# A change to a kernel

A Trainium2 kernel in raw Bass. Each change is traced through the code before it is run; then its result is given, and at the end why.

## The inputs

The reference program's inputs, by name, type and shape:

~~~text
x: float32 [16, 256, 512]
ctx_1024: float32 [16, 256, 256]
mask_BxS2_bf1: bool [16, 256]
L0_xattn_Wq: float32 [512, 2048]
L0_xattn_Wk: float32 [256, 1024]
L0_xattn_Wv: float32 [256, 1024]
L0_xattn_Wo: float32 [2048, 512]
L0_ffn_gate_w: float32 [32, 512]
L0_ffn_gate_bias: float32 [32]
L0_ffn_w1: float32 [32, 512, 256]
L0_ffn_w2: float32 [32, 256, 512]
L0_ffn_w3: float32 [32, 512, 256]
L0_ffn_shared_gate: float32 [512, 512]
L0_ffn_shared_up: float32 [512, 512]
L0_ffn_shared_down: float32 [512, 512]
~~~

## The kernel

This version passes the check below. Parts that the changes do not touch are left out, as marked.

~~~python
from contextlib import ExitStack
from itertools import groupby
import numpy as np
import concourse.bass as bass
import concourse.mybir as mybir
F32, F16, U32, U8 = mybir.dt.float32, mybir.dt.float16, mybir.dt.uint32, mybir.dt.uint8
ALU = mybir.AluOpType
ACT = mybir.ActivationFunctionType
AX = mybir.AxisListType
P = 128
B, T, D = 16, 256, 512
S, DC = 256, 256
HEADS, KV, HD = 16, 8, 128
PAIR = HEADS // KV
E, TOPK, GROUPS, TOPG = 32, 4, 4, 2
F, FS = 256, 512
ROUTE_SCALE = 2.0
CAP = 2 * (2 * 256 * TOPK // E)
N = B * T
EPG = E // GROUPS
TB, SB, KD, KC, FB, FSB = T // P, S // P, D // P, DC // P, F // P, FS // P
# ... lines 22 to 24 left out
W_S = 64.0
X_S = 64.0
# ... lines 27 to 30 left out
HE_S = 16.0
MASKED = 1e30
LN_EPS = 1e-5
SCORE_SCALE = 1.0 / float(np.sqrt(np.float32(HD)))
GLU = 1.0 / (W_S * X_S)
EY_S = HE_S * W_S / ROUTE_SCALE
PAIR_S = 16.0
EW = KD * 2 * F + FB * D
# ... lines 39 to 46 stand in the diff
    PIECES += [("d", _n - 1, t) for t in range(TB)] if _n else []
    PIECES += [("u", _n, f) for f in range(2, FSB)]
PIECES += [("d", len(LATE) - 1, t) for t in range(TB)]
EARLY = 24
RAMP = 18
# ... lines 52 to 58 stand in the diff
    def __init__(self, hi, lo):
        self.hi, self.lo = hi, lo
    def __getitem__(self, at):
        return Split(self.hi[at], self.lo[at])
class Own:
# ... lines 64 to 70 left out
def build(nc, x, ctx_t, mask, mask_cols, wq, wk, wv, wo, gate_t, gate_bias, w1, w2, w3,
          shared_gate, shared_up, shared_down, out):
    stack = ExitStack()
    with stack:
        def sbuf(name, shape, dt=F32):
            return stack.enter_context(nc.sbuf_tensor(name, [P] + list(shape), dt))
        def split(name, shape):
            both = sbuf(name, [2] + list(shape), F16)
            if len(shape) == 1:
                return Split(both[:, 0, :], both[:, 1, :])
            return Split(both[:, 0], both[:, 1])
        def signal(name):
            return stack.enter_context(nc.semaphore(name))
# ... lines 84 to 90 stand in the diff
        arena = sbuf("arena", [sum(2 * k * n for k, n in sizes)], F16)
        def carve():
            at = 0
            for k, n in sizes[:-3]:
# ... lines 95 to 102 left out
        sg_s = split("sg_s", [KD, FS])
        su_s = split("su_s", [KD, FS])
        sd_s = split("sd_s", [FSB, D])
        gate_s = split("gate_s", [KD, E])
        weight_in = [sbuf(f"weight_in{n}", [2048]) for n in range(2)]
        x_in = [sbuf(f"x_in{n}", [TB, D]) for n in range(2)]
        xn_half = sbuf("xn_half", [TB, 2, D], F16)
        xn_both = [sbuf(f"xn_both{n}", [2, KD, T], F16) for n in range(2)]
        xn_t = [Split(both[:, 0], both[:, 1]) for both in xn_both]
        ctx_in = sbuf("ctx_in", [KC, S])
        ctx_both = [sbuf(f"ctx_both{n}", [2, KC, S], F16) for n in range(2)]
# ... lines 114 to 118 left out
        q_t = split("q_t", [PAIR * T])
        k_both = sbuf("k_both", [2, S], F16)
# ... lines 121 to 129 left out
        o_t = split("o_t", [PAIR * T])
# ... lines 131 to 135 left out
        x1 = sbuf("x1", [TB, D])
        xn2_half = sbuf("xn2_half", [TB, 2, D], F16)
        xn2_both = sbuf("xn2_both", [2, KD, T], F16)
# ... lines 139 to 167 left out
        earlier = sbuf("earlier", [P], F16)
        ones = sbuf("ones", [P], F16)
# ... lines 170 to 178 left out
        ident_half = blank[:, :, :].rearrange("p e c -> p (e c)").bitcast(F16)
        expert_in = [arena[:, 2 * n * EW:2 * (n + 1) * EW].bitcast(F32) for n in range(AHEAD)]
        expert_w = [Split(arena[:, 2 * n * EW:(2 * n + 1) * EW], arena[:, (2 * n + 1) * EW:(2 * n + 2) * EW])
                    for n in range(AHEAD, AHEAD + HELD)]
        rows_in = [rows.bitcast(F16) for rows in (x_in[0][:, 0, :], x_in[0][:, 1, :], x_in[1][:, 0, :], x_in[1][:, 1, :])]
        rows_both = [both[:, :, :, :].rearrange("p h k t -> p (h k t)")[:, 0:2 * D].rearrange(
            "p (h k c) -> p h k c", h=2, k=KD) for both in xn_both]
# ... lines 186 to 191 left out
        expert_h_t = [Split(*(half[:, n * FB * P:(n + 1) * FB * P].rearrange("p (f c) -> p f c", f=FB)
                              for half in (q_t.hi, q_t.lo))) for n in range(2)]
        expert_y = [x1[:, t, :] for t in range(TB)] + [
            xn2_half[:, t, :, :].rearrange("p h d -> p (h d)").bitcast(F32) for t in range(TB)] + [
            both[:, :, :, :].rearrange("p h k t -> p (h k t)")[:, 2 * D:4 * D].bitcast(F32) for both in xn_both]
        def as_x2t(place):
            return place.rearrange("p (h k t) -> p h k t", h=2, k=KD)
        x2t_place = [as_x2t(weight_in[1][:, 0:1024].bitcast(F16)), as_x2t(weight_in[1][:, 1024:2048].bitcast(F16)),
                     xn2_both[:, :, :, :], as_x2t(xn_half[:, :, :, :].rearrange("p t h d -> p (t h d)"))]
        def x2t_both(z):
            return x2t_place[LATE.index(z)] if z in LATE[:4] else xn2_both[:, :, :, :]
# ... lines 203 to 207 left out
        pair_match = [one_hot[:, :, :, :].rearrange("p t k e -> p (t k e)").bitcast(F16)[:, n * P:(n + 1) * P]
                      for n in range(2)]
        pair_y = o_t
        scratch = picked[:, :, :, :].rearrange("p t k e -> p (t k e)")
        row_f, to_spare, hits = scratch[:, 0:E], scratch[:, E:2 * E], scratch[:, 2 * E:2 * E + 1]
        second_rows = scratch[:, 3 * E:3 * E + E // 2].bitcast(U32)
        shared_y = [[weight_in[0][:, (2 * n + t) * D:(2 * n + t + 1) * D] for t in range(TB)] for n in range(2)]
        ps_score = [bank("ps_score0"), bank("ps_score1")]
        ps_fill = [bank("ps_fill0"), bank("ps_fill1")]
        ps_head = bank("ps_head")
        ps_query = bank("ps_query")
# ... lines 219 to 225 stand in the diff
        in_ctx, in_mask, in_const, out_blank = (signal(n) for n in ("in_ctx", "in_mask", "in_const", "out_blank"))
        in_weight = [signal(f"in_weight{n}") for n in range(4)]
        xt_turned, x2t_turned, out_rows, out_xn2, in_table = (signal(n) for n in ("xt_turned", "x2t_turned", "out_rows", "out_xn2", "in_table"))
        turned = [signal(f"turned{n}") for n in range(PAIR)]
        scattered = [signal(f"scattered{n}") for n in range(2)]
# ... lines 231 to 237 stand in the diff
        pe_x2t, pe_gate, pe_rank, pe_up, pe_down = (
            signal(n) for n in ("pe_x2t", "pe_gate", "pe_rank", "pe_up", "pe_down"))
        pe_rows, pe_eup, pe_eht, pe_ey = (signal(n) for n in ("pe_rows", "pe_eup", "pe_eht", "pe_ey"))
        weight_hi, xn_hi, key_hi, query_hi, value_hi, head_hi, xn2_hi, ctx_hi, norm_hi = (
            signal(n) for n in ("weight_hi", "xn_hi", "key_hi", "query_hi", "value_hi", "head_hi", "xn2_hi", "ctx_hi",
                                "norm_hi"))
        glu_hi, eht_hi = signal("glu_hi"), signal("eht_hi")
        expert_hi = [signal(f"expert_hi{n}") for n in range(3)]
        weight_lo, xn_lo, key_lo, query_lo, value_lo, head_lo, xn2_lo, ctx_lo, norm_lo = (
            signal(n) for n in ("weight_lo", "xn_lo", "key_lo", "query_lo", "value_lo", "head_lo", "xn2_lo", "ctx_lo",
                                "norm_lo"))
        glu_lo, eht_lo = signal("glu_lo"), signal("eht_lo")
        expert_lo = [signal(f"expert_lo{n}") for n in range(3)]
        value_scaled, masked, maxed, exped, prob_scaled, last_scaled, last_lo = (
            signal(n) for n in ("value_scaled", "masked", "maxed", "exped", "prob_scaled", "last_scaled", "last_lo"))
        x_stats, x_rstd, x_normed = (signal(n) for n in ("x_stats", "x_rstd", "x_normed"))
        x1_done, x1_stats, x1_rstd, x1_normed = (signal(n) for n in ("x1_done", "x1_stats", "x1_rstd", "x1_normed"))
        gate_exp, used, weighed, placed, slotted = (
            signal(n) for n in ("gate_exp", "used", "weighed", "placed", "slotted"))
        ident_halved, last_copied, rows_copied = (signal(n) for n in ("ident_halved", "last_copied", "rows_copied"))
        tanhed, hid, shared_done, staged = (signal(n) for n in ("tanhed", "hid", "shared_done", "staged"))
        table_scaled, etanhed, ehid, scaled_y = (signal(n) for n in ("table_scaled", "etanhed", "ehid", "scaled_y"))
        dve_own, pool_own = signal("dve_own"), signal("pool_own")
        matched, pe_merged, pair_hi, pair_lo = (signal(n) for n in ("matched", "pe_merged", "pair_hi", "pair_lo"))
# ... lines 262 to 270 left out
        jobs = [by_columns("wk", wk_s, wk, KC, 0, 512, 0), by_columns("wq", wq_s, wq, KD, 0, 256, 1),
                by_columns("wv", wv_s, wv, KC, 0, 512, 2), by_columns("wq", wq_s, wq, KD, 1, 256, 3),
                by_columns("wq", wq_s, wq, KD, 2, 256, 0), by_rows("wo", wo_s, wo, PAIR, D, 0, 1),
                by_columns("wv", wv_s, wv, KC, 1, 512, 2), by_columns("wq", wq_s, wq, KD, 3, 256, 3),
                by_rows("wo", wo_s, wo, PAIR, D, 1, 0), by_columns("wk", wk_s, wk, KC, 1, 512, 1)]
        for c in range(2, KV):
            if c + 2 < KV:
                jobs.append(by_columns("wq", wq_s, wq, KD, c + 2, 256, len(jobs) % 4))
            jobs.append(by_rows("wo", wo_s, wo, PAIR, D, c, len(jobs) % 4))
        jobs += [("gate", gate_s, rows_of(gate_t), KD, E, 0)]
        jobs += [by_rows("sg", sg_s, shared_gate, 2, FS, n, (1, 2)[n]) for n in range(2)]
        jobs += [by_rows("su", su_s, shared_up, 2, FS, n, (3, 0)[n]) for n in range(2)]
        jobs += [by_rows("sd", sd_s, shared_down, 2, D, n, (2, 3)[n]) for n in range(2)]
# ... lines 284 to 294 left out
        def first(b, j):
# ... lines 296 to 300 left out
            if j == 7:
                return ("down", z, 0) if z < DEFER else None
            return {3: ("gate", z), 6: ("rank", z)}.get(j)
        def second(b, j):
# ... lines 305 to 310 left out
            if z >= DEFER:
                return None
            return ("up", z, j - 3) if j < 7 else ("down", z, 1)
        before = {}
        for bank_no, first_use in ((0, [("value", 0, 0, 1)]), (1, [("key", 0), ("value", 0, 0, 0)])):
            held = list(first_use)
            for i in range(TURNS):
                b, j = divmod(i, KV)
                filler = (second, first)[bank_no](b, j)
                if filler:
                    held.append(filler)
                if bank_no == 1 and i + 1 < TURNS:
                    held.append(("key", i + 1))
# ... lines 324 to 338 left out
        def ups(n, f):
            return FSB * (DEFER + n) + f
        def downs(n, t):
            return TB * (DEFER + n) + t
        def piece_emptied(k):
# ... lines 344 to 350 stand in the diff
        assert len(additions) == E + len(LATE) - 1
        adds_done, adds_before, total = {}, {}, 0
        for kind, together in groupby(additions, key=lambda what: (what[0], what[1] // 2 if what[0] == "x" else 0)):
            together = list(together)
# ... lines 355 to 359 left out
        def scaled_at(e):
            return e if e % 2 else e + 2
        def sync_program(sp):
# ... lines 363 to 371 left out
            def load_x(b):
# ... lines 373 to 378 left out
                sp.dma_start(x_in[b % 2][:, :, :], x[b * T:(b + 1) * T, :].rearrange("(t p) d -> p t d", p=P)).then_inc(
# ... lines 380 to 385 left out
            def load_mask(b):
                if b:
                    sp.wait_ge(masked, b)
                sp.dma_start(mask_in[:, :], mask[b:b + 1, :].broadcast_to([P, S])).then_inc(in_mask, 16)
            def store_rows(z, t):
                if z < DEFER:
# ... lines 392 to 394 left out
                r = z * T + t * P
                sp.dma_start(out[r:r + P, :], x1[:, t, :]).then_inc(out_rows, 16)
            def store_xn2(z):
                sp.wait_ge(xn2_lo, TB * (z + 1))
                sp.dma_start(xn2_rows[z * T:(z + 1) * T, :].rearrange("(t p) d -> p t d", p=P),
# ... lines 400 to 406 left out
            def turn_xn2(z, t):
                if z > DEFER + 2:
                    sp.wait_ge(pe_gate, z)
                    sp.wait_ge(out_x2t, 16 * (z - DEFER - 2))
                elif z:
                    sp.wait_ge(pe_up, FSB * min(z, DEFER))
                if z == DEFER:
                    sp.wait_ge(weight_lo, JOBS)
                sp.wait_ge(xn2_lo, TB * z + t + 1)
                sp.dma_start_transpose(x2t_both(z)[:, :, :, t * P:(t + 1) * P].rearrange("p h k c -> p (h k) c"),
                                       xn2_half[:, t, :, :].rearrange("p h d -> p (h d)")).then_inc(x2t_turned, 16)
            def keep_x2t(z):
                sp.wait_ge(x2t_turned, 16 * TB * (z + 1))
# ... lines 420 to 426 stand in the diff
            def turn_probs(i):
                for h in range(PAIR):
                    cells = slice(h * TB, (h + 1) * TB)
                    if i and h == 0:
# ... lines 431 to 439 left out
            def load_expert(e):
                w = expert_in[e % AHEAD]
                if e < AHEAD:
# ... lines 443 to 445 left out
                else:
                    sp.wait_ge(expert_lo[2], e - AHEAD + 1)
                sig = in_expert[e % AHEAD]
# ... lines 449 to 458 left out
            sp.dma_start(bias_row[:, :], gate_bias.broadcast_to([P, E])).then_inc(in_const, 16)
# ... lines 460 to 470 left out
            for i in range(TURNS):
# ... lines 472 to 478 left out
                if j == 7 and 0 < b <= DEFER:
# ... lines 480 to 487 left out
                if j == 1 and b > DEFER:
# ... lines 489 to 492 left out
                if j == 4 and b - 1 in LATE[4:]:
                    keep_x2t(b - 1)
                next_chunks(split_amid.get(i, ()))
                if j == 7 and 0 < b <= DEFER:
# ... lines 497 to 505 stand in the diff
        def pool_program(pool):
            own = Own(pool_own)
            def constants():
                pool.memset(ident[:, :], 0.0).then_inc(consts, 1)
# ... lines 510 to 558 left out
            def ctx_high(b):
# ... lines 560 to 562 left out
                pool.tensor_scalar(ctx_s[b % 2].hi, ctx_in[:, :, :], C_S, 1.0, ALU.mult, ALU.mult).then_inc(ctx_hi, 1)
# ... lines 564 to 583 left out
            def hidden_split(z, f):
# ... lines 585 to 587 left out
                pool.tensor_scalar(h_t.hi[:, f, :], hidden[:, :], 1.0, 1.0, ALU.mult, ALU.mult).then_inc(glu_hi, 1)
                pool.wait_ge(glu_hi, FSB * z + f + 1)
                pool.tensor_tensor(h_t.lo[:, f, :], hidden[:, :], h_t.hi[:, f, :], ALU.subtract).then_inc(glu_lo, 1)
            def late_split(k):
# ... lines 592 to 601 left out
                pool.tensor_scalar(both.hi[:, f, :], src[:, :], 1.0, 1.0, ALU.mult, ALU.mult).then_inc(glu_hi, 1)
                pool.wait_ge(glu_hi, u + 1)
                pool.tensor_tensor(both.lo[:, f, :], src[:, :], both.hi[:, f, :], ALU.subtract).then_inc(glu_lo, 1)
            def add_shared(n):
                for t in range(TB):
                    r = LATE[n] * T + t * P
                    pool.wait_ge(staged, TB * n + t + 1)
                    if t == 0:
                        pool.wait_ge(out_rows, 16 * TB * (LATE[n] + 1))
# ... lines 611 to 636 left out
            def add_rows(e):
                pool.wait_ge(scaled_y, scaled_at(e))
                pool.wait_ge(added, adds_before["x", e])
                if e % 2:
                    pool.wait_ge(matched, e // 2 + 1)
# ... lines 642 to 719 left out
        def act_program(act):
            def weight_high(n):
                act.wait_ge(in_weight[jobs[n][5]], 16 * (same_buffer(n).index(n) + 1))
                act.activation(jobs[n][1].hi, weight_buf(n), ACT.Copy, scale=W_S).then_inc(weight_hi, 1)
            def key_high(i):
# ... lines 725 to 727 left out
                act.activation(k_t.hi, ps_fill[1][:, 0:S], ACT.Copy, scale=1.0 / (W_S * C_S)).then_inc(key_hi, 1)
            def query_high(i):
# ... lines 730 to 732 left out
                act.activation(q_t.hi, ps_query[:, :], ACT.Copy, scale=1.0 / (W_S * X_S)).then_inc(query_hi, 1)
            def value_high(ps, b, half, s):
# ... lines 735 to 738 left out
                act.activation(v_s[b % 2].hi[:, s, half * 512:(half + 1) * 512], ps[:, :], ACT.Copy,
                               scale=value_scale[:, n:n + 1]).then_inc(value_hi, 1)
            def xn_high(b, t):
# ... lines 742 to 744 left out
                act.activation(xn_half[:, t, 0, :], xn_full(b)[:, t, :], ACT.Copy, scale=X_S).then_inc(xn_hi, 1)
            def xn2_high(z, t):
# ... lines 747 to 752 left out
                act.activation(xn2_half[:, t, 0, :], xn2_full[:, t, :], ACT.Copy, scale=X_S).then_inc(xn2_hi, 1)
            def last_copy(t):
                act.wait_ge(pe_x2t, t + 1)
                act.activation(x2t_both(B - 1)[:, :, :, t * P:(t + 1) * P], ps_last[t].rearrange(
                    "p (h k c) -> p h k c", h=2, k=KD), ACT.Copy, scale=1.0).then_inc(last_copied, 1)
            def store_last():
                z = B - 1
                act.dma_start(xn2_rows[z * T:(z + 1) * T, :].rearrange("(t p) d -> p t d", p=P),
                              xn2_half[:, :, :, :].rearrange("p t h d -> p t (h d)")).then_inc(out_xn2, 16)
                for t in range(TB):
                    r = z * T + t * P
                    act.dma_start(out[r:r + P, :], x1[:, t, :]).then_inc(out_rows, 16)
            def piece_high(k):
                kind, n, at = PIECES[k]
                if kind == "d":
                    return
                u, both = ups(n, at), late_h_t[n % 2]
                act.wait_ge(hid, u + 1)
                act.wait_ge(glu_lo, u)
                act.wait_ge(pe_down, downs(n - 1, 0))
# ... lines 773 to 779 stand in the diff
                    act.wait_ge(hid, u)
                    act.activation(tanh_g[:, :], ps[:, 0:T], ACT.Tanh, scale=0.5 * GLU).then_inc(tanhed, 1)
                    if k in NOT_BY_POOL:
                        piece_high(k)
                else:
# ... lines 785 to 787 left out
                    elif n > 2:
                        act.wait_ge(added, adds_done["s", n - 2])
                    act.activation(shared_y[n % 2][at], ps[:, :], ACT.Copy, scale=1.0 / (HS_S * W_S)).then_inc(staged, 1)
            def gate_exp_neg(ps, z):
                act.wait_ge(pe_gate, z + 1)
                act.activation(exp_neg[:, :, :], ps[:, 0:TB * E].rearrange("p (t e) -> p t e", e=E), ACT.Exp,
                               scale=-1.0 / (W_S * X_S)).then_inc(gate_exp, 1)
            def shared_tanh(ps, z, f):
# ... lines 796 to 798 left out
                act.activation(tanh_g[:, :], ps[:, 0:T], ACT.Tanh, scale=0.5 * GLU).then_inc(tanhed, 1)
            def filler(use, ps):
# ... lines 801 to 805 left out
                elif kind == "gate":
                    gate_exp_neg(ps, *at)
                elif kind == "up":
                    shared_tanh(ps, *at)
            def exps(i):
                for c in range(CELLS):
                    act.wait_ge(maxed, CELLS * i + c + 1)
                    act.activation(probs[:, c, :], probs[:, c, :], ACT.Exp, bias=neg_max[:, c:c + 1], scale=-1.0,
                                   accum_out=prob_sum[:, c:c + 1]).then_inc(exped, 1)
            def scale_last(i):
                act.wait_ge(prob_scaled, i + 1)
                c = CELLS - 1
                act.activation(probs[:, c, :], probs[:, c, :], ACT.Copy, scale=prob_scale[:, c:c + 1]).then_inc(
                    last_scaled, 1)
            def head_high(i):
# ... lines 821 to 823 left out
                act.activation(o_t.hi, ps_head[:, :], ACT.Copy, scale=1.0 / P_S).then_inc(head_hi, 1)
            def expert_high(e, part):
                if part == 0:
                    act.wait_ge(in_expert[e % AHEAD], 48 * (e // AHEAD + 1))
# ... lines 828 to 831 left out
                elif part == 2 and e >= HELD:
                    act.wait_ge(pe_ey, e - HELD + 1)
                at = slice(part * THIRD, (part + 1) * THIRD)
                act.activation(expert_w[e % HELD].hi[:, at], expert_in[e % AHEAD][:, at], ACT.Copy, scale=W_S).then_inc(
                    expert_hi[part], 1)
            def copy_rows(e):
# ... lines 838 to 840 left out
                act.activation(rows_both[e % 2], ps_rows.rearrange("p (h k c) -> p h k c", h=2, k=KD), ACT.Copy,
                               scale=1.0).then_inc(rows_copied, 1)
            def expert_tanh(e):
# ... lines 844 to 846 left out
                act.activation(expert_tanh_g, ps_score[e % 2][:, 0:F], ACT.Tanh, scale=0.5 * GLU).then_inc(etanhed, 1)
            def expert_ht_high(e):
                act.wait_ge(pe_eht, e + 1)
                if e >= 2:
                    act.wait_ge(pe_ey, e - 1)
                act.activation(expert_h_t[e % 2].hi, ps_head[:, 0:FB * P].rearrange("p (f c) -> p f c", f=FB), ACT.Copy,
                               scale=1.0).then_inc(eht_hi, 1)
            def scale_y(e):
                if e % 2:
                    act.wait_ge(pe_ey, e + 1)
                else:
                    act.wait_ge(pe_merged, e // 2 + 1)
                if e >= 6:
                    act.wait_ge(added, adds_done["x", e - 6])
# ... lines 861 to 871 stand in the diff
                xn_high(0, t)
            for n in (0, 1):
                weight_high(n)
            key_high(0)
# ... lines 876 to 879 left out
            for i in range(TURNS + 1):
# ... lines 881 to 886 left out
                if i == 0:
                    value_high(ps_fill[1], 0, 0, 0)
                if i < TURNS:
                    filler(first(b, j), ps_fill[1])
# ... lines 891 to 896 left out
                if i == 0:
                    value_high(ps_fill[0], 0, 0, 1)
# ... lines 899 to 903 left out
                if i < TURNS:
                    filler(second(b, j), ps_fill[0])
# ... lines 906 to 926 left out
            gate_exp_neg(ps_fill[1], z)
# ... lines 928 to 930 left out
                piece(k)
                expert_high(e, part)
            for k in range(14, EARLY - 1):
                piece(k)
# ... lines 935 to 941 stand in the diff
                    expert_high(e + HELD, 0)
# ... lines 943 to 949 stand in the diff
                    piece_high(BESIDE[e])
                if e + HELD < E:
                    expert_high(e + HELD, 1)
# ... lines 953 to 961 stand in the diff
                dve.wait_ge(weight_hi, n + 1)
                dve.scalar_tensor_tensor(jobs[n][1].lo, weight_buf(n), W_S, jobs[n][1].hi, ALU.mult,
                                         ALU.subtract).then_inc(weight_lo, 1)
            def bn_rows(which, src, t):
# ... lines 966 to 971 left out
            def x_stats_row(b, t):
                if b == 0:
                    dve.wait_ge(in_x[0] if t else in_first, 16)
                elif t == 0:
# ... lines 976 to 985 left out
            def residual(z, t):
# ... lines 987 to 989 left out
                dve.scalar_tensor_tensor(x1[:, t, :], ps_out[t][:, :], 1.0 / (V_S * W_S), x_in[z % 2][:, t, :], ALU.mult,
# ... lines 991 to 1003 left out
            def ctx_low(b):
                dve.wait_ge(ctx_hi, b + 1)
                dve.scalar_tensor_tensor(ctx_s[b % 2].lo, ctx_in[:, :, :], C_S, ctx_s[b % 2].hi, ALU.mult,
                                         ALU.subtract).then_inc(ctx_lo, 1)
            def key_low(i):
                dve.wait_ge(key_hi, i + 1)
                dve.scalar_tensor_tensor(k_t.lo, ps_fill[1][:, 0:S], 1.0 / (W_S * C_S), k_t.hi, ALU.mult,
                                         ALU.subtract).then_inc(key_lo, 1)
            def query_low(i):
                dve.wait_ge(query_hi, i + 1)
                dve.scalar_tensor_tensor(q_t.lo, ps_query[:, :], 1.0 / (W_S * X_S), q_t.hi, ALU.mult,
                                         ALU.subtract).then_inc(query_lo, 1)
            def value_low(ps, b, half, s):
                dve.wait_ge(value_hi, 4 * b + 2 * half + s + 1)
                n, cols = b * SB + s, slice(half * 512, (half + 1) * 512)
                dve.scalar_tensor_tensor(v_s[b % 2].lo[:, s, cols], ps[:, :], value_scale[:, n:n + 1],
                                         v_s[b % 2].hi[:, s, cols], ALU.mult, ALU.subtract).then_inc(value_lo, 1)
# ... lines 1021 to 1028 left out
            def shared_glu(ps, z, f):
                dve.wait_ge(tanhed, FSB * z + f + 1)
                dve.scalar_tensor_tensor(gated[:, :], tanh_g[:, :], 1.0, ps[:, 0:T], ALU.add, ALU.mult).then_inc(*own.up())
                dve.wait_ge(*own.now())
                if z or f:
                    dve.wait_ge(glu_lo, FSB * z + f)
                dve.scalar_tensor_tensor(hidden[:, :], gated[:, :], 0.5 * GLU * GLU * HS_S, ps[:, T:2 * T], ALU.mult,
                                         ALU.mult).then_inc(hid, 1)
            def piece(k):
# ... lines 1038 to 1044 stand in the diff
                dve.wait_ge(glu_lo, u - 1 if k else u)
                dve.scalar_tensor_tensor(late_hidden[f % 2][:, :], gated[:, :], 0.5 * GLU * GLU * HS_S, ps[:, T:2 * T],
                                         ALU.mult, ALU.mult).then_inc(hid, 1)
            def piece_rest(k):
                kind, n, f = PIECES[k]
                if kind == "d":
                    return
                both = late_h_t[n % 2]
                dve.wait_ge(glu_hi, ups(n, f) + 1)
                dve.scalar_tensor_tensor(both.lo[:, f, :], late_hidden[f % 2][:, :], 1.0, both.hi[:, f, :], ALU.mult,
                                         ALU.subtract).then_inc(glu_lo, 1)
# ... lines 1056 to 1059 left out
            def place(ps, z):
                dve.wait_ge(pe_rank, z + 1)
                dve.wait_ge(*own.now())
                dve.tensor_tensor(position[:, :, :], ps[:, 0:TB * E].rearrange("p (t e) -> p t e", e=E),
                                  taken[:, :].unsqueeze(1).broadcast_to([P, TB, E]), ALU.add).then_inc(*own.up())
                dve.wait_ge(*own.now())
                dve.tensor_tensor(taken[:, :], ps[:, TB * E:(TB + 1) * E], taken[:, :], ALU.add).then_inc(placed, 1)
            def filler(use, ps):
# ... lines 1068 to 1072 left out
                elif kind == "up":
                    shared_glu(ps, *at)
                elif kind == "rank":
                    place(ps, *at)
                elif kind == "down":
                    add_shared(ps, *at)
            def maxima(i):
# ... lines 1080 to 1085 left out
                for c in range(CELLS):
# ... lines 1087 to 1089 left out
                    dve.tensor_tensor_reduce(
                        out=probs[:, c, :], in0=ps_score[h][:, t * S:(t + 1) * S], in1=mask_add[b % 2][:, :],
                        scale=-SCORE_SCALE, scalar=3e38, op0=ALU.add, op1=ALU.min,
# ... lines 1093 to 1104 left out
            def head_low(i):
                dve.wait_ge(head_hi, i + 1)
                dve.scalar_tensor_tensor(o_t.lo, ps_head[:, :], 1.0 / P_S, o_t.hi, ALU.mult, ALU.subtract).then_inc(
# ... lines 1108 to 1144 left out
            def choose_5():
                dve.wait_ge(*own.now())
                dve.tensor_tensor(by_group, by_group, group_rank[:, :, :].rearrange("p t g -> p (t g)").unsqueeze(2)
                                  .broadcast_to([P, TB * GROUPS, EPG]), ALU.mult).then_inc(*own.up())
# ... lines 1149 to 1155 left out
            def choose_7():
# ... lines 1157 to 1159 left out
                for t in range(TB):
                    dve.tensor_tensor(one_hot[:, t, :, :], expert_no[:, :].unsqueeze(1).broadcast_to([P, TOPK, E]),
                                      chosen[:, t, :].unsqueeze(2).broadcast_to([P, TOPK, E]), ALU.is_equal).then_inc(
# ... lines 1163 to 1170 left out
            def pick(values):
                for t in range(TB):
                    dve.tensor_tensor(picked[:, t, :, :], one_hot[:, t, :, :],
                                      values[:, t, :].unsqueeze(1).broadcast_to([P, TOPK, E]), ALU.mult).then_inc(*own.up())
# ... lines 1175 to 1186 left out
            def choose_11(z):
# ... lines 1188 to 1190 left out
                dve.tensor_tensor(entry[z % 2][:, :, :, 1].bitcast(F32), weight[:, :, :],
                                  weight_inv[:, :].unsqueeze(2).broadcast_to([P, TB, TOPK]), ALU.mult).then_inc(weighed, 1)
# ... lines 1193 to 1200 left out
            def expert_low(e, part):
                dve.wait_ge(expert_hi[part], e + 1)
                at = slice(part * THIRD, (part + 1) * THIRD)
                dve.scalar_tensor_tensor(expert_w[e % HELD].lo[:, at], expert_in[e % AHEAD][:, at], W_S,
                                         expert_w[e % HELD].hi[:, at], ALU.mult, ALU.subtract).then_inc(
                    expert_lo[part], 1)
            def expert_glu(e):
# ... lines 1208 to 1212 left out
                if e:
                    dve.wait_ge(pe_eht, e)
                dve.scalar_tensor_tensor(expert_h, expert_gated, slot_weight[:, e:e + 1], ps[:, F:2 * F], ALU.mult,
                                         ALU.mult).then_inc(ehid, 1)
            def expert_ht_low(e):
                dve.wait_ge(eht_hi, e + 1)
                dve.scalar_tensor_tensor(expert_h_t[e % 2].lo, ps_head[:, 0:FB * P].rearrange("p (f c) -> p f c", f=FB),
# ... lines 1220 to 1226 stand in the diff
                dve.tensor_scalar(pair_match[m % 2], ps_head[:, FB * P:(FB + 1) * P], row_f[:, e + 1:e + 2], EY_S / PAIR_S,
                                  ALU.is_equal, ALU.mult).then_inc(*own.up())
                dve.wait_ge(*own.now())
                dve.reduce_sum(hits, pair_match[m % 2], AX.X).then_inc(*own.up())
                dve.wait_ge(*own.now())
                dve.scalar_tensor_tensor(second_rows[:, m:m + 1], hits, to_spare[:, e + 1:e + 2], row_f[:, e + 1:e + 2],
# ... lines 1233 to 1239 stand in the diff
                x_stats_row(0, t)
            x_norm(0)
            for t in range(TB):
                xn_rest(0, t)
# ... lines 1244 to 1254 left out
            for i in range(TURNS + 1):
# ... lines 1256 to 1287 left out
                if live:
                    prob_scales(i)
                    filler(first(b, j), ps_fill[1])
# ... lines 1291 to 1363 left out
            place(ps_fill[1], z)
# ... lines 1365 to 1367 left out
            piece_rest(10)
            for k, e, part in ((11, 0, 2), (14, 1, 0), (15, 1, 1), (16, 1, 2)):
# ... lines 1370 to 1372 left out
                piece_rest(k)
# ... lines 1374 to 1382 left out
            dve.tensor_copy(row_f, table[:, :, 0]).then_inc(table_scaled, 1)
            dve.wait_ge(table_scaled, 2)
            dve.tensor_scalar(to_spare, row_f, spare_row[:, 0:1], -PAIR_S / EY_S, ALU.subtract, ALU.mult).then_inc(
# ... lines 1386 to 1388 left out
            for e in range(E + 1):
# ... lines 1390 to 1392 left out
                    expert_low(e - 1 + HELD, 1)
                if e in BESIDE:
                    piece(BESIDE[e])
                if e + HELD < E:
# ... lines 1397 to 1408 stand in the diff
            def products(dst, pairs, start=True, stop=True):
                for n, (a, b) in enumerate(pairs):
                    pe.matmul(dst, a.hi, b.hi, start=start and n == 0, stop=False)
                    pe.matmul(dst, a.hi, b.lo, start=False, stop=False)
                    m = pe.matmul(dst, a.lo, b.hi, start=False, stop=stop and n == len(pairs) - 1)
                return m
            def transposes(ps, src, done):
                for k, columns in enumerate(src):
                    m = pe.transpose(ps[:, k * P:(k + 1) * P], columns, ident[:, :])
                m.then_inc(done, 1)
            def query(i, h):
# ... lines 1420 to 1426 left out
                m = products(ps_query[:, h * T:(h + 1) * T],
                             [(wq_s[:, k, n:n + HD], xn_t[b % 2][:, k, :]) for k in range(KD)])
                if h == PAIR - 1:
                    m.then_inc(pe_query, 1)
            def key(i):
# ... lines 1432 to 1436 left out
                products(ps_fill[1][:, 0:S], [(wk_s[:, k, g * HD:(g + 1) * HD], ctx_s[b % 2][:, k, :])
                                              for k in range(KC)]).then_inc(pe_key, 1)
            def value(ps, b, half, s):
                pe.wait_ge(ctx_lo, b + 1)
                pe.wait_ge(weight_lo, prepared["wv", half])
                products(ps[:, :], [(ctx_s[b % 2][:, k, s * P:(s + 1) * P], wv_s[:, k, half * 512:(half + 1) * 512])
                                    for k in range(KC)]).then_inc(pe_value, 1)
            def last_transposed(t):
                pe.wait_ge(xn2_lo, TB * (B - 1) + t + 1)
                for n in range(2 * KD):
                    h, k = divmod(n, KD)
# ... lines 1448 to 1454 left out
            def gate(ps, z):
# ... lines 1456 to 1458 left out
                for t in range(TB):
                    m = products(ps[:, t * E:(t + 1) * E],
                                 [(turned_rows[:, k, t * P:(t + 1) * P], gate_s[:, k, :]) for k in range(KD)])
# ... lines 1462 to 1471 left out
            def up(ps, z, f):
                x2t_ready(z)
                pe.wait_ge(weight_lo, prepared["su", 1])
                for n, w in enumerate((sg_s, su_s)):
                    m = products(ps[:, n * T:(n + 1) * T],
                                 [(w[:, k, f * P:(f + 1) * P], xn2_t[:, k, :]) for k in range(KD)])
                m.then_inc(pe_up, 1)
            def down(ps, z, t):
                pe.wait_ge(glu_lo, FSB * (z + 1))
                pe.wait_ge(weight_lo, prepared["sd", 1])
# ... lines 1482 to 1489 stand in the diff
                else:
                    pe.wait_ge(*emptied(before["end", 0]))
                if kind == "u":
                    if n >= 4:
                        pe.wait_ge(in_x2t[n - 4], 16)
                    else:
                        x2t_ready(LATE[n])
                    for m_, w in enumerate((sg_s, su_s)):
                        m = products(ps[:, m_ * T:(m_ + 1) * T],
                                     [(w[:, k_, at * P:(at + 1) * P], late_x2t(n)[:, k_, :]) for k_ in range(KD)])
                    m.then_inc(pe_up, 1)
                else:
                    pe.wait_ge(glu_lo, ups(n, FSB))
                    products(ps[:, :], [(late_h_t[n % 2][:, f, at * P:(at + 1) * P], sd_s[:, f, :])
                                        for f in range(FSB)]).then_inc(pe_down, 1)
            def filler(use, ps):
# ... lines 1506 to 1512 left out
                elif kind == "gate":
                    gate(ps, *at)
                elif kind == "rank":
                    rank(ps, *at)
                elif kind == "up":
                    up(ps, *at)
                elif kind == "down":
                    down(ps, *at)
            def scores(i):
# ... lines 1522 to 1525 left out
                for h in range(PAIR):
                    for t in range(TB):
                        c = h * T + t * P
                        m = products(ps_score[h][:, t * S:(t + 1) * S], [(q_t[:, c:c + P], k_t)])
                    m.then_inc(pe_score, 1)
            def attend(i):
# ... lines 1532 to 1535 left out
                for h in range(PAIR):
                    pe.wait_ge(turned[h], 16 * (i + 1))
                    cells = slice(h * TB, (h + 1) * TB)
                    m = products(ps_head[:, h * T:(h + 1) * T].rearrange("p (c t) -> p c t", c=TB),
                                 [(v_s[b % 2][:, s, g * HD:(g + 1) * HD], p_t[s][:, cells, :]) for s in range(SB)])
                m.then_inc(pe_head, 1)
            def project(i):
# ... lines 1543 to 1547 left out
                for t in range(TB):
                    m = products(ps_out[t][:, :], [(o_t[:, h * T + t * P:h * T + (t + 1) * P], wo_s[:, g * PAIR + h, :])
                                                   for h in range(PAIR)], start=g == 0, stop=g == KV - 1)
                m.then_inc(pe_out, 1)
            def expert_rows(e):
                pe.wait_ge(gathered[e % 4], 16 * (e // 4 + 1))
                if e:
                    pe.wait_ge(rows_copied, e)
                else:
                    pe.wait_ge(placed, B)
                rows = rows_in[e % 4].rearrange("c (h p k) -> c h k p", h=2, k=KD)
                for n in range(2 * KD):
                    m = pe.transpose(ps_rows[:, n * P:(n + 1) * P], rows[:, n // KD, n % KD, :], ident_half)
                m.then_inc(pe_rows, 1)
            def expert_up(e):
# ... lines 1563 to 1569 left out
                w = Split(*(half[:, 0:2 * THIRD].rearrange("p (m k n) -> p k m n", m=2, k=KD)
                            for half in (expert_w[e % HELD].hi, expert_w[e % HELD].lo)))
                products(ps_score[e % 2][:, :].rearrange("p (m n) -> p m n", m=2),
                         [(rows_t[e % 2][:, k, :], w[:, k]) for k in range(KD)]).then_inc(pe_eup, 1)
            def expert_hidden(e):
# ... lines 1575 to 1588 stand in the diff
                pe.wait_ge(expert_lo[2], e + 1)
                if e < 2:
# ... lines 1591 to 1606 stand in the diff
                pe.matmul(ps_out[0][:, :], zeros[:, 0:P], zeros, start=True, stop=True)
            key(0)
            for h in range(PAIR):
                query(0, h)
            for i in range(TURNS + 1):
                b, j = divmod(i, KV)
                if i == 0:
                    filler(("value", 0, 0, 0), ps_fill[1])
                if i < TURNS:
                    scores(i)
                if i == 0:
                    filler(("value", 0, 0, 1), ps_fill[0])
                if i + 1 < TURNS:
                    query(i + 1, 0)
                if i < TURNS:
                    filler(first(b, j), ps_fill[1])
# ... lines 1623 to 1628 left out
                if i < TURNS:
                    filler(second(b, j), ps_fill[0])
# ... lines 1631 to 1645 left out
            gate(ps_fill[1], z)
            for k in range(7, 11):
                piece(k)
            pe.wait_ge(gate_exp, z + 1)
            rank(ps_fill[1], z)
            for k in range(11, EARLY - 1):
                piece(k)
# ... lines 1653 to 1671 stand in the diff
        block.scalar(act_program)
        block.vector(dve_program)
        block.tensor(pe_program)
def kernel(x, ctx_1024, mask_BxS2_bf1, L0_xattn_Wq, L0_xattn_Wk, L0_xattn_Wv, L0_xattn_Wo, L0_ffn_gate_w, L0_ffn_gate_bias,
# ... lines 1676 to 1679 left out
    arrays = {
        "x": np.asarray(x).reshape(N, D),
        "ctx_t": np.asarray(ctx_1024).reshape(B * S, DC).T,
        "mask": mask,
        "mask_cols": mask.reshape(B * SB, P).T,
        "wq": L0_xattn_Wq, "wk": L0_xattn_Wk, "wv": L0_xattn_Wv, "wo": L0_xattn_Wo,
        "gate_t": np.asarray(L0_ffn_gate_w).T,
# ... lines 1687 to 1690 left out
    arrays = {k: np.ascontiguousarray(a) for k, a in arrays.items()}
    nc = bacc.Bacc("TRN2", target_bir_lowering=False, num_devices=1)
    args = [nc.dram_tensor(k, a.shape, mybir.dt.from_np(a.dtype), kind="ExternalInput").ap() for k, a in arrays.items()]
    out = nc.dram_tensor("out_rows_dram", (N + 2 * CAP, D), F32, kind="ExternalOutput").ap()
    build(nc, *args, out)
    got = run_bass_kernel_spmd(nc, [arrays], core_ids=[0])
    return got.results[0]["out_rows_dram"][:N].reshape(B, T, D)
~~~

## The check

Each version is built for the chip and then run in the instruction-level simulator with its race detector on. The run must end, and the outputs must be finite and agree with the reference within bounds. A version can fail by a data race, a semaphore race, a deadlock, NaN or inf, wrong values, a read of memory that it has not written, or a refusal by the build. The simulator fills memory that was never written with NaN and refuses most reads of bytes that still belong to an earlier tile.

## Change 1, to the kernel above

~~~diff
--- before.py
+++ after.py
@@ -39,8 +39,9 @@
 THIRD = EW // 3
 AHEAD = 6
 HELD = 3
-DEFER = 9
-LATE = (9, 10, 14, 15, 11, 12, 13)
+DEFER = 8
+LATE = (8, 9, 14, 15, 10, 11, 12, 13)
+KEPT = len(LATE) - 4
 PIECES = []
 for _n in range(len(LATE)):
     PIECES += [("u", _n, f) for f in range(2)]
@@ -52,7 +53,7 @@
 NOT_BY_POOL = (10, 11, 14, 15, 16)
 BESIDE = {}
 for _e in range(E):
-    if _e % 8 != 7 and EARLY + len(BESIDE) < len(PIECES):
+    if EARLY + len(BESIDE) < len(PIECES):
         BESIDE[_e] = EARLY + len(BESIDE)
 assert EARLY + len(BESIDE) == len(PIECES)
 class Split:
@@ -84,7 +85,7 @@
         def bank(name):
             return stack.enter_context(nc.psum_tensor(name, [P, 512], F32))
         xn2_rows = nc.dram_tensor("xn2_rows", (N + CAP, 2 * D), F16, kind="Internal").ap()
-        x2t_kept = nc.dram_tensor("x2t_kept", (3, P, 2 * KD * T), F16, kind="Internal").ap()
+        x2t_kept = nc.dram_tensor("x2t_kept", (KEPT, P, 2 * KD * T), F16, kind="Internal").ap()
         slot_table = nc.dram_tensor("slot_table", (CAP * E, 2), U32, kind="Internal").ap()
         sizes = [(KC, KV * HD), (KC, KV * HD), (KD, HEADS * HD), (HEADS, D), (SB, KV * HD), (SB, KV * HD),
                  (CELLS, S), (CELLS, S), (CELLS, S)]
@@ -219,7 +220,10 @@
         ps_out = [bank("ps_out0"), bank("ps_out1")]
         ps_last = [ps[:, :].bitcast(F16) for ps in ps_score]
         ps_rows = ps_fill[1][:, :].bitcast(F16)
-        ps_piece = [ps_fill[0], ps_query]
+        def piece_bank(k):
+            return ps_query if k % 2 and k < EARLY else ps_fill[0]
+        def y_bank(e):
+            return ps_out[1] if e % 2 else (ps_out[0], ps_query)[e // 2 % 2]
         consts = signal("consts")
         in_x = [signal(f"in_x{n}") for n in range(2)]
         in_first = signal("in_first")
@@ -231,7 +235,7 @@
         gathered = [signal(f"gathered{n}") for n in range(4)]
         in_expert = [signal(f"in_expert{n}") for n in range(AHEAD)]
         out_x2t = signal("out_x2t")
-        in_x2t = [signal(f"in_x2t{n}") for n in range(3)]
+        in_x2t = [signal(f"in_x2t{n}") for n in range(KEPT)]
         added_first, added = signal("added_first"), signal("added")
         pe_key, pe_query, pe_value, pe_score, pe_head, pe_out = (
             signal(n) for n in ("pe_key", "pe_query", "pe_value", "pe_score", "pe_head", "pe_out"))
@@ -344,7 +348,8 @@
             kind, n, at = PIECES[k]
             return (hid, ups(n, at) + 1) if kind == "u" else (staged, TB * n + at + 1)
         additions = [("s", n) for n in range(1, 3)]
-        add_in = {e + e % 2: (n - 1, n) for n in (4, 6) for e, k in BESIDE.items() if PIECES[k] == ("d", n, TB - 1)}
+        add_in = {max(e + e % 2, 4): ns for ns in ((3,), (4, 5), (6, 7)) for e, k in BESIDE.items()
+                  if PIECES[k] == ("d", ns[-1], TB - 1)}
         for e in range(2, E + 1, 2):
             additions += [("s", n) for n in add_in.get(e, ())]
             additions += [("x", e - 1), ("x", e - 2)]
@@ -420,7 +425,7 @@
                 sp.dma_start(x2t_kept[z - LATE[4]], xn2_both[:, :, :, :].rearrange("p h k t -> p (h k t)")).then_inc(
                     out_x2t, 16)
             def load_x2t(n):
-                sp.wait_ge(out_x2t, 48)
+                sp.wait_ge(out_x2t, 16 * KEPT)
                 sp.wait_ge(pe_up, ups(n - 4, FSB))
                 sp.dma_start(x2t_place[n % 4].rearrange("p h k t -> p (h k t)"), x2t_kept[n - 4]).then_inc(
                     in_x2t[n - 4], 16)
@@ -497,9 +502,9 @@
                     store_rows(b - 1, 1)
             for e in range(E):
                 load_expert(e)
-                if AHEAD - 1 <= e < AHEAD + 2:
+                if AHEAD - 1 <= e < AHEAD - 1 + KEPT:
                     load_x2t(e - AHEAD + 5)
-            sp.wait_ge(out_x2t, 48)
+            sp.wait_ge(out_x2t, 16 * KEPT)
             sp.wait_ge(out_rows, 16 * TB * B)
             sp.wait_ge(out_xn2, 16 * B)
             sp.wait_ge(out_blank, 64)
@@ -773,7 +778,7 @@
                 act.activation(both.hi[:, at, :], late_hidden[at % 2][:, :], ACT.Copy, scale=1.0).then_inc(glu_hi, 1)
             def piece(k):
                 kind, n, at = PIECES[k]
-                ps = ps_piece[k % 2]
+                ps = piece_bank(k)
                 if kind == "u":
                     u = ups(n, at)
                     act.wait_ge(pe_up, u + 1)
@@ -861,11 +866,12 @@
                 elif e < 4:
                     act.wait_ge(out_rows, 16 * TB * B)
                     act.wait_ge(out_xn2, 16 * B)
-                act.activation(expert_y[e % 6], ps_out[e % 2][:, :], ACT.Copy, scale=1.0 / EY_S).then_inc(scaled_y, 1)
-                if e % 2:
-                    if e > 1:
-                        act.wait_ge(pe_merged, e // 2)
-                    act.activation(pair_y.hi, ps_out[1][:, :], ACT.Copy, scale=PAIR_S / EY_S).then_inc(pair_hi, 1)
+                act.activation(expert_y[e % 6], y_bank(e)[:, :], ACT.Copy, scale=1.0 / EY_S).then_inc(scaled_y, 1)
+            def pair_high(e):
+                act.wait_ge(pe_ey, e + 1)
+                if e > 1:
+                    act.wait_ge(pe_merged, e // 2)
+                act.activation(pair_y.hi, y_bank(e)[:, :], ACT.Copy, scale=PAIR_S / EY_S).then_inc(pair_hi, 1)
             act.wait_ge(consts, CONSTS)
             act.activation(prob_sum[:, 0:TB], minus_half[:, :], ACT.Exp)
             for t in range(TB):
@@ -935,7 +941,7 @@
             copy_rows(0)
             piece(EARLY - 1)
             copy_rows(1)
-            for e in range(E + 1):
+            for e in range(E + 2):
                 if e < E:
                     expert_tanh(e)
                 if e + HELD < E:
@@ -943,7 +949,7 @@
                 if e in BESIDE:
                     piece(BESIDE[e])
                 if e >= 2 and e % 2 == 0:
-                    scale_y(e - 1)
+                    pair_high(e - 1)
                 if e < E:
                     expert_ht_high(e)
                 if e in BESIDE:
@@ -953,9 +959,11 @@
                 if e + 2 < E:
                     copy_rows(e + 2)
                 if e >= 2 and e % 2 == 0:
-                    scale_y(e - 2)
+                    scale_y(e - 1)
                 if HELD <= e + 2 < E:
                     expert_high(e + 2, 2)
+                if e >= 3 and e % 2:
+                    scale_y(e - 3)
         def dve_program(dve):
             own = Own(dve_own)
             def weight_low(n):
@@ -1038,7 +1046,7 @@
                 kind, n, f = PIECES[k]
                 if kind == "d":
                     return
-                u, ps = ups(n, f), ps_piece[k % 2]
+                u, ps = ups(n, f), piece_bank(k)
                 dve.wait_ge(tanhed, u + 1)
                 dve.scalar_tensor_tensor(gated[:, :], tanh_g[:, :], 1.0, ps[:, 0:T], ALU.add, ALU.mult).then_inc(*own.up())
                 dve.wait_ge(*own.now())
@@ -1220,7 +1228,7 @@
                                          1.0, expert_h_t[e % 2].hi, ALU.mult, ALU.subtract).then_inc(eht_lo, 1)
             def match(e):
                 m = e // 2
-                dve.wait_ge(pe_eht, e + 1)
+                dve.wait_ge(pe_eht, e + 2)
                 dve.wait_ge(table_scaled, 3)
                 if m >= 2:
                     dve.wait_ge(pe_merged, m - 1)
@@ -1233,7 +1241,7 @@
                                          ALU.mult, ALU.add).then_inc(matched, 1)
             def pair_rest(e):
                 dve.wait_ge(pair_hi, e // 2 + 1)
-                dve.scalar_tensor_tensor(pair_y.lo, ps_out[1][:, :], PAIR_S / EY_S, pair_y.hi, ALU.mult,
+                dve.scalar_tensor_tensor(pair_y.lo, y_bank(e + 1)[:, :], PAIR_S / EY_S, pair_y.hi, ALU.mult,
                                          ALU.subtract).then_inc(pair_lo, 1)
             dve.wait_ge(consts, CONSTS)
             for t in range(TB):
@@ -1397,12 +1405,12 @@
                     expert_low(e + HELD, 0)
                 if e < E:
                     expert_ht_low(e)
+                if e in BESIDE:
+                    piece_rest(BESIDE[e])
                 if e >= 2 and e % 2 == 0:
                     pair_rest(e - 2)
-                if e in BESIDE:
-                    piece_rest(BESIDE[e])
-                if e < E and e % 2 == 0:
-                    match(e)
+                if e < E and e % 2:
+                    match(e - 1)
                 if HELD <= e + 1 < E:
                     expert_low(e + 1, 2)
         def pe_program(pe):
@@ -1482,8 +1490,10 @@
                 products(ps[:, :], [(h_t[:, f, t * P:(t + 1) * P], sd_s[:, f, :]) for f in range(FSB)]).then_inc(pe_down, 1)
             def piece(k):
                 kind, n, at = PIECES[k]
-                ps = ps_piece[k % 2]
-                if k >= 2:
+                ps = piece_bank(k)
+                if k > EARLY:
+                    pe.wait_ge(*piece_emptied(k - 1))
+                elif k >= 2:
                     pe.wait_ge(*piece_emptied(k - 2))
                 elif k == 1:
                     pe.wait_ge(query_lo, TURNS)
@@ -1575,14 +1585,14 @@
                 pe.wait_ge(ehid, e + 1)
                 if e:
                     pe.wait_ge(eht_lo, e)
-                    pe.wait_ge(matched, (e + 1) // 2)
+                    pe.wait_ge(matched, e // 2)
                 else:
                     pe.wait_ge(head_lo, TURNS)
                 cols = expert_h.rearrange("c (p f) -> c f p", f=FB)
                 columns = [cols[:, f, :] for f in range(FB)]
-                if e % 2 == 0:
+                if e % 2:
                     pe.wait_ge(table_scaled, 3)
-                    columns.append(row_f[:, e:e + 1].broadcast_to([P, P]))
+                    columns.append(row_f[:, e - 1:e].broadcast_to([P, P]))
                 transposes(ps_head, columns, pe_eht)
             def expert_down(e):
                 pe.wait_ge(eht_lo, e + 1)
@@ -1591,16 +1601,19 @@
                     pe.wait_ge(x1_done, TB * B)
                 elif e % 2:
                     pe.wait_ge(pair_lo, e // 2)
+                    pe.wait_ge(scaled_y, scaled_at(e - 2))
+                elif e == 2:
+                    pe.wait_ge(*piece_emptied(EARLY - 1))
                 else:
-                    pe.wait_ge(scaled_y, scaled_at(e - 2))
+                    pe.wait_ge(scaled_y, scaled_at(e - 4))
                 w = expert_w[e % HELD][:, 2 * THIRD:]
-                products(ps_out[e % 2][:, :], [(expert_h_t[e % 2][:, f, :], w[:, f * D:(f + 1) * D])
+                products(y_bank(e)[:, :], [(expert_h_t[e % 2][:, f, :], w[:, f * D:(f + 1) * D])
                                                for f in range(FB)], stop=e % 2 == 1).then_inc(pe_ey, 1)
             def merge(e):
                 pe.wait_ge(matched, e // 2 + 1)
                 pe.wait_ge(pair_lo, e // 2 + 1)
-                pe.matmul(ps_out[0][:, :], pair_match[e // 2 % 2], pair_y.hi, start=False, stop=False)
-                pe.matmul(ps_out[0][:, :], pair_match[e // 2 % 2], pair_y.lo, start=False, stop=True).then_inc(pe_merged, 1)
+                pe.matmul(y_bank(e)[:, :], pair_match[e // 2 % 2], pair_y.hi, start=False, stop=False)
+                pe.matmul(y_bank(e)[:, :], pair_match[e // 2 % 2], pair_y.lo, start=False, stop=True).then_inc(pe_merged, 1)
             pe.wait_ge(consts, CONSTS)
             zeros = xn2_half[:, 0, 0, :]
             for _ in range(RAMP):
@@ -1653,19 +1666,19 @@
             expert_rows(0)
             piece(EARLY - 1)
             expert_rows(1)
-            for e in range(E + 1):
+            for e in range(E + 2):
                 if e < E:
                     expert_up(e)
+                if e >= 3 and e % 2:
+                    merge(e - 3)
                 if e in BESIDE:
                     piece(BESIDE[e])
-                if e >= 1:
+                if 1 <= e <= E:
                     expert_down(e - 1)
+                if e + 2 < E:
+                    expert_rows(e + 2)
                 if e < E:
                     expert_hidden(e)
-                if e + 2 < E:
-                    expert_rows(e + 2)
-                if e >= 2 and e % 2 == 0:
-                    merge(e - 2)
         block = stack.enter_context(nc.Block())
         block.sync(sync_program)
         block.gpsimd(pool_program)
~~~

### Trace

1. The diff, in order.
 - Constants: DEFER 9→8, LATE gains an eighth entry, KEPT = 4.
 - BESIDE loses its `_e % 8 != 7` gap.
 - `x2t_kept` and `in_x2t` are sized by KEPT.
 - `ps_piece` becomes `piece_bank(k)`; `y_bank(e)` is new, over ps_out[0], ps_out[1] and ps_query.
 - `add_in` is rewritten.
 - `load_x2t` and the sync loop use KEPT.
 - ACT: `pair_high` is split out of `scale_y`, and the loop runs to E + 2.
 - DVE: `match` moves to odd turns, and `piece_rest` goes before `pair_rest`.
 - PE: `piece` waits, `expert_hidden`, `expert_down`, `merge` and the loop order.

2. Piece counts. Eight late blocks give FSB = 4 ups and TB = 2 downs each, so 48 pieces. EARLY = 24 leaves 24 for BESIDE, e = 0..23, and k = 24 + e. The order is u0,0 u0,1, u0,2 u0,3, then per n: u,u,d,d,u,u, then the last d,d. For n ≥ 1, k = 4+6(n-1) starts u,u, followed by d(n-1),0 d(n-1),1, u2, u3. Thus n=4 starts at 22: u4,0=22, u4,1=23, d3=24,25, u4,2=26, 27; n=5: 28,29, d4=30,31, 32,33; n=6: 34,35, d5=36,37, 38,39; n=7: 40,41, d6=42,43, 44,45; d7=46,47. The assert holds.

3. Additions. d3,1 = k 25, e=1, key max(2,4)=4; ns (4,5): d5,1 = 37, e=13, key 14; (6,7): d7,1 = 47, e=23, key 24. The assertion wants E + 7: additions has 2 for s1 and s2, then 3,4,5,6,7 makes 7, plus 32. It holds.

4. Does ACT's staging deadlock against those additions? `act.wait_ge(added, adds_done["s", n - 2])` precedes staging of n: n=5 (e=12) needs s3, queued at 4, before x3 and x2. Staging n=6 (k=42, e=18) needs s4, queued at 14, which needs staged through n=5 at e=13. n=7 (k=46, e=22) needs s5, also at 14, before x13 and x12. n=4 at k=30 (e=6) needs s2, queued first. `scale_y(e)` for e ≥ 6 waits `adds_done["x", e - 6]`. Turn 12 runs scale_y(11) needing x5, fine. Turn 18 piece needs s4 and s5; preceding x's up to 11 were scaled by turn 13. Pool order inside late_split is partly left out, yet no cycle is visible.

5. scaled_y numbering. ACT now issues scale_y(e-1) at even e and scale_y(e-3) at odd e: turn 2: y1; turn 3: y0; turn 4: y3; turn 5: y2; last: turn 32: y31, turn 33: y30. `scaled_at(odd e)` = e: y1→1, y3→3. `scaled_at(even)` = e+2: y0→2, y2→4. Matches.

6. Banks of y. Even e: e=0 ps_out0, e=2 ps_query, e=4 ps_out0. `expert_down(4)` waits scaled_at(0)=2, so y0 is evacuated after its merge. `expert_down(2)` waits `piece_emptied(EARLY - 1)`: k=23 uses ps_query (odd, < 24). Piece 23 is u4,1, so the wait is on hid ups(4,1)+1, after DVE's last read of that bank. e=6 into ps_query waits scaled_at(2)=4. For odd: expert_down(3) waits pair_lo 1 and scaled_at(1)=1; both readers of ps_out1 are covered. ACT's pair_high read precedes pair_lo through pair_hi.

7. Are ACT and DVE reading ps_out1 at once? ACT's scale_y(e-1) at even e reads y_bank(e-1) with `act.wait_ge(pe_ey, e + 1)`, while DVE's pair_rest reads the same bank after pair_hi. Formerly scale_y came first, then pair_hi, then DVE, so an order held. Now ACT issues pair_high(1), expert_ht_high(2), piece_high, expert_high(part 1), copy_rows(4), then scale_y(1), and nothing printed in scale_y for odd e waits on pair_lo. Lines 861 on show waits on `added`, out_rows and out_xn2 for small e; the lines between `if e >= 6` and `elif e < 4` are in full. For odd e ≥ 6, the wait is `added`.

8. Does an intermediate wait order it? ACT's copy_rows(e+2) waits on pe_rows e+3. PE at turn e: expert_up, piece, expert_down(e-1), expert_rows(e+2), expert_hidden(e). expert_down(e-1), with e-1 odd, waits pair_lo (e-1)//2, which is the previous pair. At turn 2, expert_down(1) has no pair_lo for pair 0. So copy_rows gives no ordering on pair_rest(0). ACT's expert_ht_high(2) needs pe_eht 3, thus ehid 3, which DVE issues at turn 2 before pair_rest. The piece's waits: piece_high at turn 2 waits hid, issued by DVE before, glu_lo u and pe_down. expert_high(e+HELD,1), part 1, has no wait in the printed lines; 828 to 831 are left out.

9. DVE order at even turn e: expert_glu, expert_low(.,1), piece, expert_low(.,0), expert_ht_low, piece_rest, pair_rest. ACT: pair_high, expert_ht_high, piece_high, expert_high(1), copy_rows, scale_y. DVE's piece_rest waits glu_hi from piece_high, and expert_ht_low waits eht_hi; then pair_rest starts, while ACT does expert_high(1) and copy_rows and then scale_y. An instruction in ACT reading [P,512] ps_out1 and DVE reading the same bank: no semaphore orders the two. Is this a fault for the check? The Trainium skill's PSUM page says two different engines on one bank and quadrant at once collide, reads against reads included. The check lists a data race, and a race detector may model only write conflicts, or bank conflicts in actual time.

10. Does the passing code itself hold such reads? Before: scale_y(e-1) read ps_out[1] then pair_high, then DVE; strictly ordered. Elsewhere, `key_high` then `key_low`, `value_high` then `value_low`, all wait the ACT read. In the passing `expert_ht_high` / `expert_ht_low` on ps_head: ACT reads columns 0:FB*P, DVE waits eht_hi. `match` reads ps_head with `dve.wait_ge(pe_eht, e + 1)` after expert_ht_low. So same-bank reads are serialised in printed places. In the new code match(e-1) at odd e follows expert_ht_low(e), which waited eht_hi; ACT's next ps_head read is expert_ht_high(e+1), needing pe_eht, whose hidden waits `matched`, e//2: e+1 even gives (e+1)//2, covering match(e-1). That closes.

11. Other orders. expert_hidden(odd e) waits matched e//2, i.e. earlier pairs; ps_head was last read by expert_ht_low(e-1), covered by eht_lo. merge(e-3) at odd e runs after expert_up(e): it waits matched (e-3)//2+1, made by DVE at turn e-2, and pair_lo made at turn e-1. pair_rest(e-1's pair) at turn e-1 needs pair_high(e-2): pe_ey e-1, from turn e-1. No cycle. merge(0) accumulates into ps_out0, left open since e=0; expert_down(2) opened ps_query, a different bank. row_f column e-1 is sent with match's e+1 comparison; both agree.

12. pieces beside. piece_bank(24..47) is ps_fill0; the wait for k > 24 is piece_emptied(k-1). Piece 24 waits k-2 = 22, the same bank; piece 23 was ps_query. ACT turn order: expert_tanh, piece; the DVE staging of a d piece is by ACT. expert_rows uses ps_fill1, separate. x2t: LATE[4:] = 10..13 index 0..3 through `z - LATE[4]`; load_x2t(4..7) run at e=5..8 of sync. place n%4=0..3; place 2 is xn2_both, loaded after ups(6-4) complete and after block 13's keep, 16*KEPT. place 3 is xn_half, for n=7 after pe_up of n=3. load_x2t(7) needs pe_up of ups(3,FSB), k=21, early. expert_in reloads queued afterwards do not cycle. expert_y[2..3] overlays xn2_half, not xn_half; expert_y[4..5] overlays xn_both. No clash.

13. Weighing. Deadlock, numbering, reuse and accumulation all close. What remains is steps 7 to 9: ACT's `scale_y(e - 1)` and DVE's `pair_rest(e - 2)` both read ps_out1 with only pair_hi behind them. Pair_high is ordered before pair_rest, but the later scale_y is ordered with nothing, and the ACT work in between, about two sizeable activations, makes overlap depend on timing. The riskiest bank access is therefore left without a closing line, and a PSUM bank conflict is the forecast.

Verdict before the run: it fails with a data race (chance of passing: 36 in 100).

### Result

The version failed with a data race.

~~~text
PsumBankConflict: PSUM bank conflict (core 0): DVE READ(ps_out1) and the earlier Activation READ(ps_out1) both use PSUM bank 7, partitions 0-31, and nothing orders them: the earlier instruction is Activation instruction #1295 and engine DVE is only synchronized with Activation instructions through #1292.
Prior Instruction I-7570 : ACT Activation wait:S[out_xn2]>=256 out=[dt.float32@x1_set+512:[[1024, 128], [1, 512]]] in=[dt.float32@ps_out1_set:[[512, 128], [1, 512]], 0, 0.001953125, 0] func=ActivationFunctionType.Copy  update:S[scaled_y]++1
Current Instruction I-13874 : DVE TensorScalarPtr wait:S[pair_hi]>=1 out=[dt.float16@o_t_set+512:[[1024, 128], [1, 512]]] in=[dt.float32@ps_out1_set:[[512, 128], [1, 512]], 0.03125, dt.float16@o_t_set:[[1024, 128], [1, 512]]] op0=AluOpType.mult reverse0=False op1=AluOpType.subtract reverse1=False apply_transpose=False is_tensor_scalar_addr=False is_scalar_tensor_tensor=True is_tensor_tensor_scan=False negate_second_output=False  update:S[pair_lo]++1
~~~

## Trying a fix

Steps 7 and 9 found it. Bank 7 is `ps_out1`; ACT #1295, scale 0.001953125 into `x1`, is `scale_y(1)`; DVE's read, scale 0.03125, is `pair_rest(0)`, synchronized only through #1292. Odd `scale_y` must wait for that pair's `pair_lo`.

~~~diff
--- before.py
+++ after.py
@@ -859,5 +859,5 @@
             def scale_y(e):
                 if e % 2:
-                    act.wait_ge(pe_ey, e + 1)
+                    act.wait_ge(pair_lo, e // 2 + 1)
                 else:
                     act.wait_ge(pe_merged, e // 2 + 1)
~~~

Count e // 2 + 1 is reached by `pair_rest(e - 1)`, so every odd `scale_y` reads after DVE, and through `pair_hi` after `pe_ey`. At turn 2 DVE needs only `pair_high`, `expert_ht_high` and `piece_high`, which ACT issues earlier; turn 32 also has its `pair_rest`. No wait cycle shows. The remaining risk is a second fault in the new staging, late x2t loads or left-out waits, hidden by this stop. Chance of passing: 79 in 100.

The patched version passed the check.

The run confirms that the `pair_lo` wait closes the conflict and that no wait cycle or second fault shows; it was not run on a chip. The patch cures the fault and gives up the overlap of the odd `scale_y` with `pair_rest`; what ACT issues after that `scale_y` waits behind it too. The forecast's "DVE needs only `pair_high`, `expert_ht_high` and `piece_high`" is false: `expert_low(5, 0)` also needs `expert_high(5, 0)`, and DVE's `piece(26)` needs the `tanhed` of ACT's `piece(26)`. ACT issues both earlier in turn 2, so they close no cycle.

## Why change 1 failed

The deciding rule, in the message and in the Trainium skill's PSUM page, is that two engines on one bank and quadrant must be ordered, reads included. Before the change, ACT's in-order queue read the bank for `scale_y` before `pair_hi` was raised. The page measured ScalarE-read with VectorE-read colliding in 20 of 20 executes, and says that colliding readers mostly get wrong data.

The trace in hindsight. The forecast before the change was run was right, and steps 7 to 9 decided it.

Step 8 rests partly on left-out waits of `copy_rows` and `expert_high`; the message settles that they order nothing here. Step 9's doubt whether read against read counts is settled too: the detector reports it. Step 4's deadlock check leaned on left-out lines of Pool; the failing run settled little there, but the patched version ran to its end.

In step 11 the word "opened" is out of order: in PE's turn 3 `merge(0)` comes before `expert_down(2)`, and the banks differ either way. The 48 pieces, k = 24 + e, the 39 additions, the `scaled_at` values and the banks of y agree with the code on a recount.

To carry over. When a change splits or reorders two reads of one PSUM bank on one engine, and another engine reads the same bank and quadrant, check that some chain of waits still orders each of them against that engine's read. Either the semaphore that the other engine waits for is raised after the last of them, or the moved read waits, directly or through other waits, for the other engine's read.
